# A change to a kernel

A Trainium2 kernel in raw Bass. Each change is traced through the code before it is run; then its result is given, and at the end why.

## The inputs

The reference program's inputs, by name, type and shape:

~~~text
x: float32 [3125, 64]
src: int32 [100000]
dst: int32 [100000]
edge_attr_128: float32 [100000, 128]
edge_attr_64: float32 [100000, 64]
edge_type_32: int32 [100000]
L0_gnn_relation_weight: float32 [32, 64, 64]
L0_gnn_res_w1: float32 [64, 64]
L0_gnn_res_w2: float32 [64, 64]
L2_gnn_W_f: float32 [256, 64]
L2_gnn_b_f: float32 [64]
L2_gnn_W_s: float32 [256, 64]
L2_gnn_b_s: float32 [64]
L3_gnn_W1l: float32 [64, 320]
L3_gnn_b1l: float32 [320]
L3_gnn_W1r: float32 [64, 320]
L3_gnn_b1r: float32 [320]
L3_gnn_att1: float32 [5, 64]
L3_gnn_bias1: float32 [64]
L3_gnn_W2l: float32 [64, 320]
L3_gnn_b2l: float32 [320]
L3_gnn_W2r: float32 [64, 320]
L3_gnn_b2r: float32 [320]
L3_gnn_att2: float32 [5, 64]
L3_gnn_bias2: float32 [64]
L3_gnn_Wfc: float32 [64, 64]
L3_gnn_bfc: float32 [64]
~~~

## The kernel

This version passes the check below. Parts that the changes do not touch are left out, as marked.

~~~python
from contextlib import ExitStack, contextmanager
import concourse.bass as bass
from concourse import mybir
P = 128
N, D = 3125, 64
E = 100000
R = 32
H = 5
HD = H * D
DE = 128
NB = N // 125
NR = P * NB
# ... lines 13 to 17 left out
K = 28
NCH = J // K
CE = 128
CS = 2 * CE
CH = EP // CS
# ... lines 23 to 27 left out
S = NT * TS
# ... lines 29 to 31 left out
EG = 4
CW = P * EG
NC = EP // CW
WN = NB
# ... lines 36 to 39 left out
U = 6
FP = 16
assert LS >= NC + NWIN + 1 and LS % (2 * U) == 0 and NC % 2 == 0
WR = 42
ZC = D + 2
ZH = H * ZC
TR = ZH + D
KC = 12
# ... lines 48 to 51 left out
CR, CQ = 112, J // 112
PN, BP = 4, 8
NP = 1568
# ... lines 55 to 63 left out
class Chain:
    def __init__(self, eng, sem):
        self.eng, self.sem, self.n, self.turn = eng, sem, 0, None
    def count(self):
        return self.n if self.turn is None else self.turn + self.n
    def mark(self, ins):
        self.n += 1
        ins.then_inc(self.sem, 1)
        return self.count()
    def wait(self, at=None):
        self.eng.wait_ge(self.sem, self.count() if at is None else at)
    def link(self, ins):
        self.mark(ins)
        self.wait()
    def begin(self, i, each):
        self.before, self.each, self.turn = self.n, each, i * each
    def end(self, turns):
        assert self.n - self.before == self.each, (self.n - self.before, self.each)
        self.n = self.before + self.each * turns
        self.turn = None
class Space:
# ... lines 85 to 89 left out
    def ps(self, name, shape, dt=f32):
        return self.ctx.enter_context(self.nc.psum_tensor(self.own(name), shape, dt))
    def sem(self, name):
        self.sems.append(self.ctx.enter_context(self.nc.semaphore(self.own(name))))
        return self.sems[-1]
# ... lines 95 to 112 left out
def setup(nc, g, a):
# ... lines 114 to 124 left out
    with phase(nc) as s:
# ... lines 126 to 137 left out
        rows = s.sem("rows")
        zeroed, zeros = s.sem("zeroed"), s.sem("zeros_stored")
        zerof = s.sb("zerof", [P, D])
        with nc.Block() as block:
# ... lines 142 to 166 left out
            def _(v):
# ... lines 168 to 186 left out
                v.wait_ge(rows, 1)
# ... lines 188 to 197 left out
            def _(pe):
# ... lines 199 to 201 left out
                pe.matmul(psR[:, 1, 0:P], ones[:, :], diag[:, 1, :], start=True, stop=True).then_inc(rows, 1)
def gather_columns(pool, table, width, index, stage, buf, c, i, k, done, staged):
    c.link(pool.tensor_copy(stage[:, k, :], index[:, bass.ds((i * 2 + k) * K, K)]))
    pool.sem_inc(staged, 1)
    for j in range(K):
        pool.indirect_dma_start(buf[:, k, j, 0:width] if width == buf.shape[3] else buf[:, k, j, D:2 * D], None,
                                table, bass.IndirectOffsetOnAxis(stage[:, k, j:j + 1], 0)).then_inc(done[k], 16)
def first_tables(nc, g, a):
    g.hpST, g.same = g.pairs.sb("hpST", [P, J], i32), g.pairs.sb("same", [P, NP])
# ... lines 211 to 213 left out
    PT = NP // CR
    with phase(nc) as t:
        w = t.sb("relw", [P, R * D])
        xT = t.sb("xT", [P, 2, P])
        stage = t.sb("stage", [P, 2, R, 2 * D])
# ... lines 219 to 226 left out
        last, last_i = t.sb("last", [CR, CQ]), t.sb("last_i", [CR, CQ], i32)
        upto, pair_i, pair = t.sb("upto", [CR, J]), t.sb("pair_i", [CR, PT + 1], i32), t.sb("pair", [CR, PT + 1])
        column, same = t.sb("column", [CR, PT + 1]), t.sb("same_p", [CR, PT])
# ... lines 230 to 236 left out
        first_i, first = t.sb("first_i", [CH // 7, 7], i32), t.sb("first", [CH // 7, 7])
        ones, iotaI = t.sb("ones", [P, P]), t.sb("iotaI", [P, P], i32)
        diag = t.sb("diag", [CH // 7, 7, CH // 7])
        win, begin = t.sb("win", [P, CH]), t.sb("begin", [P, CH])
# ... lines 241 to 243 left out
        before = t.sb("before", [P, max(SQ, PT) + 1, J], bf16)
# ... lines 245 to 254 left out
        with nc.Block() as block:
            @block.sync
            def _(sp):
# ... lines 258 to 273 left out
                sp.dma_start(g.pair_same.rearrange("(p t) -> p t", p=CR), same[:, :]).then_inc(place_out, 16)
                sp.dma_start(g.pair_group.rearrange("(p t) -> p t", p=CR), pgroup_i[:, :]).then_inc(place_out, 16)
                sp.wait_ge(place_out, 32)
                sp.dma_start(g.same[:, :], g.pair_same.partition_broadcast(P)).then_inc(place_in, 16)
# ... lines 278 to 285 left out
            def _(pool):
# ... lines 287 to 298 left out
                for q in range(SQ):
                    for n, name in enumerate(("src", "dst")):
                        pool.indirect_dma_start(raw[:, n, q, :], None, a[name].rearrange("(c e) -> c e", e=CS),
                                                bass.IndirectOffsetOnAxis(chG_i[:, q:q + 1], 0)).then_inc(got_rows, 16)
                pool.wait_ge(keys_out, 16)
                pool.wait_ge(chosen, 1)
                for t in range(PT):
                    pool.indirect_dma_start(keys[:, t, :], None, g.key_rows,
                                            bass.IndirectOffsetOnAxis(column_i[:, t:t + 1], 0)).then_inc(got_keys, 16)
# ... lines 308 to 312 left out
            def _(pe):
                for b in range(NB):
# ... lines 315 to 319 left out
                    for h in range(2):
                        if b >= 1:
                            pe.wait_ge(half_out[h], b)
                        for q in range(2):
                            end = pe.matmul(psH[:, h, q * 512:(q + 1) * 512], xT[:, b % 2, :],
                                            w[:, (2 * h + q) * 512:(2 * h + q + 1) * 512], start=True, stop=True)
                        end.then_inc(half_made[h], 1)
                    if b == 1:
                        pe.wait_ge(wide, 1)
                        for q in range(7):
                            at = (q % 4) * (CH // 7)
                            end = pe.matmul(psX[:, q // 4, at:at + CH // 7], ones[0:CH // 7, :], diag[:, q, :],
                                            start=True, stop=True)
                        end.then_inc(spread, 1)
                pe.wait_ge(hidden, 1)
                pe.wait_ge(cols, 1)
                for q in range(CQ):
                    end = pe.transpose(psX[:, q // 4, (q % 4) * CR:(q % 4 + 1) * CR], hps[:, q, :], g.ident[0:CR, 0:CR])
                end.then_inc(turned, 1)
# ... lines 339 to 349 left out
            def _(act):
# ... lines 351 to 362 left out
                for b in range(NB):
# ... lines 364 to 372 left out
                    act.dma_start(g.hpx[0:NR * R, :].rearrange("(p b r) c -> p b (r c)", b=NB, r=R)[:, b, :],
                                  stage[:, b % 2].rearrange("p r c -> p (r c)")).then_inc(hpx_out[b % 2], 16)
# ... lines 375 to 379 left out
            def _(v):
# ... lines 381 to 397 left out
                c.link(v.tensor_copy(last[:, :], dst_i[:, :, CE - 1]))
# ... lines 399 to 409 left out
                c.link(v.tensor_tensor(begin[:, :], begin[:, :], win[:, :], ALU.add))
                def chunks(out, bounds, at, rows, n):
                    c.link(v.tensor_tensor(before[0:rows, 0:n, 0:CH], bounds[0:rows, :].unsqueeze(1).to_broadcast([rows, n, CH]),
                                           at[:, :].unsqueeze(2).to_broadcast([rows, n, CH]), ALU.is_le))
                    c.link(v.tensor_reduce(out[:, :], before[0:rows, 0:n, 0:CH], X, ALU.add))
                    c.link(v.tensor_scalar(out[:, :], out[:, :], -1.0, None, ALU.add))
                chunks(chG, begin, stepG, SP, SQ)
# ... lines 417 to 425 left out
                c.mark(v.tensor_tensor(same[:, :], column[:, 1:PT + 1], column[:, 0:PT], ALU.is_equal))
# ... lines 427 to 429 left out
                chunks(chR, begin, stepR, SP, SQ + 1)
# ... lines 431 to 451 left out
                c.link(v.tensor_copy(g.pair_base[:, :], g.pair_rel[:, 0:NP:BP]))
                rel = g.pair_rel[:, :].rearrange("o (b i) -> o b i", i=BP)
                c.mark(v.tensor_tensor(rel, rel, g.pair_base[:, :].unsqueeze(2).to_broadcast([1, NP // BP, BP]), ALU.subtract))
                v.wait_ge(keys_in, 1)
                c.link(v.tensor_tensor(keys[:, :, :], keys[:, :, :], pgroup[:, :].unsqueeze(2).to_broadcast([CR, PT, CE]), ALU.subtract))
# ... lines 457 to 459 left out
                for q in range(CQ):
                    c.mark(v.tensor_copy(g.hpST[:, q:J:CQ], psX[:, q // 4, (q % 4) * CR:(q % 4 + 1) * CR]))
# ... lines 462 to 468 left out
class Tiles:
    GS = 4
    NG = (TS + GS - 1) // GS
    RING = 3
    FIRST = 3
    UNITS = (slice(0, FIRST * GS), slice(FIRST * GS, TS))
    WIDE = TS - FIRST * GS
    def __init__(self, nc, g, s, tiles):
        self.nc, self.g, self.tiles = nc, g, tiles
        self.cols = s.sb("cols", [P, 2, 2, self.WIDE, 2], bf16)
        self.hot = s.sb("hot", [P, 2, 2 * self.WIDE, P, 2], bf16)
        self.tile = s.sb("tile", [P, tiles, NB, TC], bf16)
        self.numbers, self.unit = s.sb("lane_numbers", [P, 2, P], bf16), s.sb("unit", [P, P], bf16)
        self.half = s.sb("half_lane", [P, 2])
# ... lines 483 to 493 stand in the diff
        v.tensor_tensor(self.hot[:, k], self.cols[:, k].rearrange("p w s e -> p (w s) e").unsqueeze(2).to_broadcast([P, 2 * self.WIDE, P, 2]),
                        self.iota[:, :, :].unsqueeze(1).to_broadcast([P, 2 * self.WIDE, P, 2]), ALU.is_equal
                        ).then_inc(self.hot_made[k], 1)
    def dve_begin(self, c, v, lane):
        half = self.half
# ... lines 499 to 503 left out
        v.tensor_copy(self.unit[:, :], self.g.ident[:, :]).then_inc(self.rows_made, 1)
        c.link(v.memset(self.cols[:, :, :, :, :], -1.0))
        v.wait_ge(self.spread, 2)
    def pe_begin(self, pe):
        pe.wait_ge(self.rows_made, 3)
# ... lines 509 to 516 stand in the diff
            pe.wait_ge(self.hot_made[k], tile + 1)
        pe.wait_ge(self.moved, tile * NG + n + 1)
        for j in range(min(GS, TS - n * GS)):
            st = n * GS + j - self.UNITS[k].start
            for e in range(2):
# ... lines 522 to 530 stand in the diff
        act.sem_inc(self.moved, self.RING)
        for k in range(self.tiles):
            act.sem_inc(self.stored[k], 16)
    def move(self, act, i, r, n):
# ... lines 535 to 541 stand in the diff
        tile = i * self.tiles + r
        sp.wait_ge(self.moved, tile * self.NG + (self.NG + self.RING))
        at = bass.ds(tile * P, P) if not isinstance(tile, int) else slice(tile * P, (tile + 1) * P)
        sp.dma_start(self.g.adj[at, :], self.tile[:, r].rearrange("p a c -> p (a c)")).then_inc(self.stored[r], 16)
    def sp_end(self, sp, turns):
        for r in range(self.tiles):
            sp.wait_ge(self.stored[r], (turns + 1) * 16)
def relation_rows(nc, g, a):
    M = NP // BP // NCH
    PC, W = M * BP, BP * CE
    LAST = NCH // 2 - 1
    TB = 3
    UNIT_AT = {0: (0, 1), 3: (1, 0), 5: (1, 1), 7: (2, 0), 10: (2, 1), 12: (3, 0)}
    parts_at = [[divmod(q, Tiles.NG) for q in range(TB * Tiles.NG * n // (2 * M), TB * Tiles.NG * (n + 1) // (2 * M))]
                for n in range(2 * M)]
    assert M * BP * NCH == NP and TB * (NCH // 2) == NT and TB * Tiles.NG % Tiles.RING == 0
    with phase(nc) as s:
        stage, rows = s.sb("stage_i", [P, 2, K], i32), s.sb("rows_s", [P, 2, K, 2 * D])
        locs, near = s.sb("pair_loc", [P, 2, PC * CE], u8), s.sb("near", [P, 2, W], bf16)
# ... lines 561 to 572 stand in the diff
        blocks = g.hpx[0:NR * R, :].rearrange("(n r) c -> r n c", r=PN * R)
        with nc.Block() as block:
            @block.sync
            def _(sp):
                for k in range(2):
                    sp.sem_inc(run_out[k], 16)
                def load_locs(x, k):
                    sp.dma_start(locs[:, k, :], g.pair_locs.rearrange("p e -> (p e)")[bass.ds(x * (PC * CE), PC * CE)].partition_broadcast(P)
                                 ).then_inc(locs_in[k], 16)
                def store_runs(x, k):
                    sp.wait_ge(chained, x * PC + (PC + 17))
                    sp.dma_start(g.dst_runs[:, bass.ds(x * PC, PC), :], run[:, k]).then_inc(run_out[k], 16)
                def turn(i, first, last):
                    for k in range(2):
                        x = i * 2 + k
                        base = nc.values_load_multi_w_load_instructions(
                            g.pair_base[0:1, bass.ds(x * M, M)], engines=[mybir.EngineType.SP], min_val=0, max_val=NR // PN - BP,
                            skip_runtime_bounds_check_because="bounded where the table is made")[1]
                        for m in range(M):
                            n = k * M + m
                            sp.wait_ge(paired, batch(i, n) + 1)
                            sp.dma_start(window[:, n % 2], blocks[:, bass.ds(base[m], BP), 0:D]).then_inc(window_in[n % 2], 16)
                            if m == 2:
                                if not (last and k == 1):
                                    sp.wait_ge(hot_ready, x * M + 1)
                                    load_locs(x + 1, 1 - k)
                            if n == 2 and not first:
                                tiles.store(sp, i - 1, 2)
                            if n == 7:
                                tiles.store(sp, i, 0)
                            if n == 12:
                                tiles.store(sp, i, 1)
                            if m == 4 and not (first and k == 0):
                                store_runs(x - 1, 1 - k)
                load_locs(0, 0)
                turn(0, True, False)
                with sp.Fori(1, LAST) as i:
                    turn(i, False, False)
                turn(LAST, False, True)
                store_runs(NCH - 1, 1)
                tiles.store(sp, LAST, 2)
                tiles.sp_end(sp, NCH // 2)
                for k in range(2):
# ... lines 616 to 630 stand in the diff
                pe.sem_inc(paired, 2)
                with pe.Fori(0, NCH // 2) as i:
                    for n in range(2 * M):
                        k, m = divmod(n, M)
                        rel = nc.values_load_multi_w_load_instructions(
                            g.pair_rel[0:1, bass.ds(batch(i, n) * BP, BP)], engines=[mybir.EngineType.PE], min_val=0, max_val=BP - 1,
# ... lines 637 to 645 stand in the diff
                        for r, part in parts_at[n]:
                            tiles.products(pe, i, r, part)
            @block.scalar
            def _(act):
                for k in range(2):
# ... lines 651 to 656 stand in the diff
                    if m == 0:
                        act.wait_ge(locs_in[k], i * 16 + 16)
                    act.wait_ge(paired, batch(i, n) + 1)
# ... lines 660 to 666 stand in the diff
                            pair_hots(i, n + 1)
                        elif not last:
# ... lines 669 to 685 stand in the diff
            @block.vector
            def _(v):
                c = Chain(v, dve_c)
                v.sem_inc(chained, 16)
                v.wait_ge(numbered, 1)
                v.tensor_copy(lane[:, :], lane_i[:, :]).then_inc(laned, 1)
                v.wait_ge(laned, 1)
                v.memset(run[:, 1, PC - 1, :], 0.0).then_inc(chained, 1)
                tiles.dve_begin(c, v, lane)
                tiles.one_hots(c, v, 0, 0)
                def runs(i, n):
                    k, m = divmod(n, M)
                    if m == 0:
                        v.tensor_copy(same[:, k, :], g.same[:, bass.ds((i * 2 + k) * PC, PC)]).then_inc(told, 1)
                        v.wait_ge(told, i * 2 + k + 1)
                        v.wait_ge(run_out[k], i * 16 + 16)
                    v.wait_ge(paired, batch(i, n) + 3)
                    for j in range(BP):
# ... lines 704 to 710 stand in the diff
                        runs(i, n)
                        if n in UNIT_AT and not (last and UNIT_AT[n][0] == TB):
                            r, half = UNIT_AT[n]
                            tiles.one_hots(c, v, i * TB + r, half)
                before = c.n
                with v.Fori(0, LAST) as i:
                    c.begin(i, len(UNIT_AT))
# ... lines 718 to 721 left out
                c.end(LAST)
                turn(LAST, True)
def relation_scores(nc, g):
    B, HK = 4, K // 2
    TURNS = NCH // B
    with phase(nc) as s:
        dst_z, ef, t = (s.sb(n, [P, B, K, D]) for n in ("dst_z", "ef", "t_z"))
        sc, sj, rows = s.sb("sc", [P, B, K]), s.sb("sj", [P, J]), s.sb("score_r", [CR, CQ, CE])
        psS = s.ps("psS", [P, 2, 512])
# ... lines 731 to 736 left out
        psC, psE = s.ps("psC", [P, 512]), s.ps("psE", [P, 512])
        hot, counted = ([s.sem(f"{n}{k}") for k in range(2)] for n in ("hot", "counted"))
        made, dve, degrees, total, before, sq, sqd = (
            s.sem(n) for n in ("made", "dve", "degrees", "total", "before", "sq", "sqd"))
# ... lines 741 to 751 left out
        with nc.Block() as block:
            @block.sync
            def _(sp):
                with sp.Fori(0, TURNS) as i:
                    for k in range(B):
# ... lines 757 to 760 left out
                        sp.dma_start(t[:, k].rearrange("p j c -> p (j c)"), g.t_rows[:, bass.ds(x * (K * D), K * D)]).then_inc(t_in[k], 16)
                        load_dst(sp, mybir.EngineType.SP, x, k, 0)
                sp.wait_ge(moved, 1)
                sp.dma_start(g.score_rows[0].rearrange("(q r e) -> r q e", q=CQ, e=CE), rows[:, :, :]).then_inc(stored, 16)
# ... lines 765 to 778 left out
            def _(act):
                for k in range(B):
                    load_dst(act, mybir.EngineType.Activation, k, k, HK)
                def turn(i, last):
                    for k in range(B):
                        x = i * B + k
                        act.wait_ge(summed, x + (B + 1))
                        act.activation(ef[:, k], ef[:, k], ACT.Tanh).then_inc(tanh, 1)
                        if not last:
                            load_dst(act, mybir.EngineType.Activation, x + B, k, HK)
                with act.Fori(0, TURNS - 1) as i:
# ... lines 790 to 794 left out
            def _(v):
# ... lines 796 to 805 left out
                def count(i, k):
                    x, h = i * B + k, k % 2
                    v.wait_ge(counted[h], i * (B // 2) + (k // 2 + 1))
                    c.mark(v.tensor_copy(cols[:, h, 0, :], dstP[:, bass.ds(x * K, K)]))
                    c.link(v.tensor_copy(cols[:, h, 1, :], dstB[:, bass.ds(x * K, K)]))
                    v.tensor_tensor(hotP[:, h], cols[:, h, 0, :].unsqueeze(2).to_broadcast([P, K, P]),
                                    iotaB[:, :].unsqueeze(1).to_broadcast([P, K, P]), ALU.is_equal).then_inc(hot[h], 1)
                    v.tensor_tensor(hotB[:, h], cols[:, h, 1, :].unsqueeze(2).to_broadcast([P, K, NB]),
                                    iotaB[:, 0:NB].unsqueeze(1).to_broadcast([P, K, NB]), ALU.is_equal).then_inc(hot[h], 1)
# ... lines 815 to 827 left out
                def turn(i, last):
                    for k in range(B):
                        if k + 1 < B:
                            add(i, k + 1)
                        elif not last:
                            add(i + 1, 0)
                        count(i, k)
                        reduce(i, k)
# ... lines 836 to 845 left out
                for h in range(2):
                    v.wait_ge(turned, h + 1)
                    lo, hi = (0, 4) if h == 0 else (4, CQ)
                    end = v.tensor_copy(rows[:, lo:hi, :], psS[0:CR, h, 0:(hi - lo) * CE].rearrange("r (q e) -> r q e", e=CE))
                end.then_inc(moved, 1)
                deg, cum, tot, start, has = (w[:, n, :] for n in range(5))
                t1, q, cross, end, t2 = (w[:, n, :] for n in range(5, 10))
# ... lines 853 to 887 left out
            def _(pe):
                for h in range(2):
                    pe.sem_inc(counted[h], 1)
                pe.wait_ge(made, 4)
                pe.matmul(psC[:, 0:NB], zero[:, :], zero[:, 0:NB], start=True, stop=False, skip_group_check=True)
                with pe.Fori(0, NCH // 2) as i:
                    for h in range(2):
                        pe.wait_ge(hot[h], i * 2 + 2)
# ... lines 896 to 898 left out
                        last.then_inc(counted[h], 1)
                pe.matmul(psC[:, 0:NB], zero[:, :], zero[:, 0:NB], start=False, stop=True,
                          skip_group_check=True).then_inc(degrees, 1)
                pe.wait_ge(scored, NCH)
                for q in range(CQ):
                    end = pe.transpose(psS[0:CR, q // 4, (q % 4) * CE:(q % 4 + 1) * CE], sj[:, q * CR:(q + 1) * CR], g.ident[:, :])
                    if q in (3, CQ - 1):
                        end.then_inc(turned, 1)
# ... lines 907 to 909 left out
def carry_over(nc, g, s, heads, first, last, out, combine):
# ... lines 911 to 914 left out
    ps = s.ps("ps_carry", [P, 2, P])
    pt = s.ps("ps_carried", [P, 2, D])
    ready, turned, scanned, back, chain = (s.sem(f"carry_{n}") for n in ("ready", "turned", "scanned", "back", "chain"))
    with nc.Block() as block:
# ... lines 919 to 936 left out
        def _(pe):
            pe.transpose(ps[0:heads, 0, :], last, g.ident[:, :])
            pe.transpose(ps[0:heads, 1, :], first, g.ident[:, :]).then_inc(turned, 1)
# ... lines 940 to 943 left out
    for stage, combine in (("max", ALU.max), ("sum", ALU.add)):
# ... lines 945 to 1002 left out
def scan_columns(v, out, data, prev, cont, first, last):
    for f in range(first, last):
        end = v.tensor_tensor_scan(out[:, :, f], cont, data[:, :, f], prev[:, f:f + 1], ALU.mult, ALU.add)
# ... lines 1006 to 1035 left out
    def turn(self, act, i, k):
        act.wait_ge(self.scanned, i * 2 + k + 3)
        act.wait_ge(self.free[k], i + 1)
        act.activation(self.run[:, k], self.sums[:, k].rearrange("p c j -> p j c"), ACT.Copy).then_inc(self.ready, 1)
# ... lines 1040 to 1051 left out
def weighted_sums(nc, g):
    with phase(nc) as s:
        rows, ws = s.sb("rows", [P, 2, K, D]), s.sb("ws", [P, 2, K])
        sums = Sums(g, s, [s.pool_sem(g, k) for k in range(2)])
        flags = s.ps("flags_w", [P, 2, 512])
        got = [s.sem(f"got{k}") for k in range(2)]
        dve_c, weighted, relaid, firsts = s.sem("dve_c"), s.sem("weighted"), s.sem("relaid"), s.sem("firsts")
        zero, zeroed, zeros = s.sb("zero_rows", [P, (EP + NR) * D // P // 16]), s.sem("zeroed"), s.sem("zeros_stored")
        with nc.Block() as block:
            @block.sync
            def _(sp):
                with sp.Fori(0, NCH // 2) as i:
                    for k in range(2):
                        sp.wait_ge(relaid, i * 2 + k + 1)
                        sp.dma_start(rows[:, k].rearrange("p j c -> p (j c)"),
                                     g.x_src[0:EP, :].rearrange("(p j) c -> p (j c)", p=P)[:, bass.ds((i * 2 + k) * (K * D), K * D)]
                                     ).then_inc(got[k], 16)
            @block.vector
            def _(v):
                c = Chain(v, dve_c)
                sums.dve_begin(c, v)
                def weigh(i, k):
                    c.link(v.tensor_copy(ws[:, k, :], g.score[:, 0, bass.ds((i * 2 + k) * K, K)]))
                    v.wait_ge(got[k], i * 16 + 16)
# ... lines 1076 to 1091 left out
                def turn(i, last):
                    weigh(i, 1)
                    scan(i, 0)
                    if not last:
                        weigh(i + 1, 0)
                    scan(i, 1)
# ... lines 1098 to 1109 left out
            def _(act):
# ... lines 1111 to 1117 left out
                def relay(i, k):
# ... lines 1119 to 1123 left out
                    act.activation(sums.msg[:, k], rows[:, k].rearrange("p j c -> p c j"), ACT.Copy).then_inc(relaid, 1)
                def turn(i, last):
                    relay(i, 1)
                    sums.turn(act, i, 0)
                    if not last:
                        relay(i + 1, 0)
                    sums.turn(act, i, 1)
# ... lines 1131 to 1139 left out
class NodeSums:
# ... lines 1141 to 1147 left out
    def ends(self, pool, lo, hi):
        for b in range(lo, hi):
            pool.indirect_dma_start(self.out[:, b, :], None, self.g.scanned,
                                    bass.IndirectOffsetOnAxis(self.g.idxEnd[:, b:b + 1], 0)).then_inc(self.got_e, 16)
    def carries(self, pool):
        pool.wait_ge(self.kept, 16)
        for b in range(NB):
            pool.indirect_dma_start(self.part[:, b, :], None, self.g.carry,
                                    bass.IndirectOffsetOnAxis(self.g.idxCar[:, b:b + 1], 0)).then_inc(self.got_c, 16)
# ... lines 1157 to 1213 left out
        S, nout = len(srcs), out.shape[3]
# ... lines 1215 to 1247 left out
def layernorm(v, c, data, tmp, stat, var_ready, std_ready, at=1):
# ... lines 1249 to 1258 left out
def root(act, stat, var_ready, std_ready, at=1):
    act.wait_ge(var_ready, at)
    act.activation(stat[:, 2, :], stat[:, 1, :], ACT.Sqrt).then_inc(std_ready, 1)
def relation_output(nc, g, a, nbh):
    with phase(nc) as s:
# ... lines 1264 to 1267 left out
        ps = s.ps("psw", [D, 2, D])
# ... lines 1269 to 1308 left out
        self.later, self.last = t.sb("later", [TC, TC]), t.sb("last", [TC, TC])
# ... lines 1310 to 1319 left out
        later, last, mine, equal, cross = self.later, self.last, self.mine, self.equal, self.cross
# ... lines 1321 to 1344 left out
def propagate(nc, g, y, joins, scale, final):
    B = 3
    with phase(nc) as s:
# ... lines 1348 to 1353 left out
        join_in, joined, kept, scaled, low, high, split, got, chain = (
            s.sem("join_in"), s.sem("joined"), s.sem("kept"), s.sem("scaled"), s.sem("low"), s.sem("high"), s.sem("split"), s.pool_sem(g, 0), s.sem("chain"))
        halves = (slice(0, 13), slice(13, NB))
        with nc.Block() as block:
# ... lines 1358 to 1397 left out
            def _(v):
# ... lines 1399 to 1417 left out
                if final:
                    v.wait_ge(got, WD * 16)
                    c.link(v.tensor_tensor(y[:, :, :], y[:, :, :], g.dinv[:, :].unsqueeze(2).to_broadcast([P, NB, D]), ALU.mult))
            @block.scalar
            def _(act):
                for k in range(B):
                    act.sem_inc(stored[k], 16)
                for n, told in ((0, high), (1, low)):
                    for h, at in enumerate(halves):
                        act.wait_ge(scaled, 2 * n + h + 1)
                        act.activation(parts[:, at, n, :], rest[:, at], ACT.Copy).then_inc(told, 1)
# ... lines 1429 to 1446 left out
def add_norm(nc, g, terms, first=None):
# ... lines 1448 to 1462 left out
def put_nodes(nc, g, h):
    with phase(nc) as s:
        put, sent, got = s.sem("put"), s.pool_sem(g, 0), s.pool_sem(g, 1)
# ... lines 1466 to 1501 left out
def gated_convolution(nc, g, a):
    G = 4
    NG = K // G
    SPR = 4
    with phase(nc) as s:
# ... lines 1507 to 1519 left out
        stage = s.sb("stage_i", [P, 2, K], i32)
        both = s.sb("both", [P, 2, K, 2 * D])
# ... lines 1522 to 1525 left out
        gate, core = s.sb("gate", [P, 4, G, D]), s.ps("core", [P, 2, G, D])
# ... lines 1527 to 1529 left out
        two = lambda name: [s.sem(f"{name}{k}") for k in range(2)]
        loaded_s, loaded_e, spread = (two(n) for n in ("starts_in", "ea_in", "spread"))
        got = [s.pool_sem(g, k) for k in range(2)]
        dve_c, pool_c, staged, w_in = s.sem("dve_c"), s.sem("pool_c"), s.sem("staged"), s.sem("w_in")
        turned, both_out, made, logs, low, sig, chained, multiplied = (
# ... lines 1535 to 1537 left out
        with nc.Block() as block:
# ... lines 1539 to 1555 left out
                def turn(i, last):
                    load_edges(i, 0)
                    load_starts(i, 1)
                    load_edges(i, 1)
                    if not last:
                        load_starts(i + 1, 0)
                    sums.store(sp, i, 0)
                    sp.wait_ge(sums.stored[0], i * 16 + 16)
                    sp.sem_inc(sums.free[0], 1)
# ... lines 1565 to 1616 left out
                def turn(i, first):
                    for n in range(2 * NG + 2):
                        if n == 4 and not first:
                            sums.turn(act, i - 1, 1)
                            sums.store(act, i - 1, 1)
                        if n == NG + 5:
                            sums.turn(act, i, 0)
                            act.wait_ge(sums.stored[1], i * 16 + 16)
                            act.sem_inc(sums.free[1], 1)
                        if n < 2 * NG:
                            act.wait_ge(turned, grp(i, 0, n) + ahead)
                            act.wait_ge(made, grp(i, 0, n) + (ahead - 2))
                            act.activation(bothT[:, n % 2], psB[:, n % 2], ACT.Copy).then_inc(both_out, 1)
                        if 1 <= n <= 2 * NG:
                            q = n - 1
                            act.wait_ge(made, grp(i, 0, q) + ahead)
                            if q >= 4:
                                act.wait_ge(low, grp(i, 0, q - 4) + 1)
                            act.activation(la[:, q % 4], psZ[:, q % 4], ACT.Abs).then_inc(chained, 1)
                            act.wait_ge(chained, i * (4 * NG) + 2 * q + 1)
                            act.activation(la[:, q % 4], la[:, q % 4], ACT.Exp, scale=-1.0).then_inc(chained, 1)
                            act.wait_ge(chained, i * (4 * NG) + 2 * q + 2)
                            act.activation(la[:, q % 4], la[:, q % 4], ACT.Ln, bias=1.0).then_inc(logs, 1)
                        if n >= 2:
                            q = n - 2
                            act.wait_ge(low, grp(i, 0, q) + 1)
                            act.activation(gate[:, q % 4], gate[:, q % 4], ACT.Exp).then_inc(sig, 1)
# ... lines 1644 to 1650 left out
            def _(v):
# ... lines 1652 to 1657 left out
                def spread_starts(i, k, part, parts):
# ... lines 1659 to 1662 left out
                    end = scan_columns(v, both[:, k], starts[:, k], both[:, 1 - k, K - 1, 0:D], cont_row,
# ... lines 1664 to 1678 left out
                def turn(i, last):
                    for n in range(2 * NG + 3):
                        if 0 <= n - 1 < SPR:
                            spread_starts(i, 1, n - 1, SPR)
                        if 0 <= n - NG - 1 < SPR and not last:
                            spread_starts(i + 1, 0, n - NG - 1, SPR)
                        if n >= 3:
                            multiply(i, n - 3)
                        if 1 <= n <= 2 * NG:
                            q = n - 1
                            v.wait_ge(logs, grp(i, 0, q) + 1)
                            if q >= 2:
                                v.wait_ge(multiplied, grp(i, 0, q - 2))
                            v.scalar_tensor_tensor(gate[:, q % 4], psZ[:, q % 4, :, 0:D], 0.0, la[:, q % 4, :, 0:D],
                                                   ALU.min, ALU.subtract)
                            v.scalar_tensor_tensor(core[:, q % 2], psZ[:, q % 4, :, D:2 * D], 0.0, la[:, q % 4, :, D:2 * D],
                                                   ALU.max, ALU.add).then_inc(low, 1)
# ... lines 1696 to 1741 left out
def window_steps(g, a, t, psW, psT):
    first_i, first = t.sb("wfirst_i", [NC // 2, 2], i32), t.sb("wfirst", [NC // 2, 2])
    ones, iotaI = t.sb("wones", [P, P]), t.sb("wiotaI", [P, WN], i32)
    diag, begin = t.sb("wdiag", [NC // 2, 2, NC // 2]), t.sb("wbegin", [P, NC])
    chunk_i, step_i = t.sb("wchunk_i", [P, 2, NC // 2], i32), t.sb("wstep_i", [LP, LQ], i32)
    before = t.sb("wbefore", [LP, LQ, NC], bf16)
# ... lines 1748 to 1750 left out
        t.sem(n) for n in ("loaded", "made", "dve", "spread", "wide", "chosen", "rows_in", "ready", "turned", "kept", "back"))
    got = t.pool_sem(g, 2)
# ... lines 1753 to 1824 left out
def edge_tables(g, a, t, psP, psT):
# ... lines 1826 to 1841 left out
    upto_out, upto_in, parted, counted, chosen, rows_in, ready, turned, tab, back = (
        t.sem(n) for n in ("upto_out", "upto_in", "parted", "counted", "chosen", "rows_in", "ready", "turned", "tab", "back"))
    got = t.pool_sem(g, 3)
# ... lines 1845 to 1955 left out
def gat_edges(nc, g, h, selfs):
    G = 2
    NG = KC // G
    SLOTS = 4
    KS = 2 * KC // SLOTS
    GS = KS // G
    with phase(nc) as s:
        stage = s.sb("stage_i", [P, SLOTS, KS], i32)
        rows, near = s.sb("rows_p", [P, SLOTS, KS, TR]), s.sb("near", [3 * WR, KC * CE], bf16)
        parts = s.sb("parts_r", [3 * WR, NWR, ZH], bf16)
        locs, hot = s.sb("locs", [3 * WR, 2, KC * CE], bf16), s.sb("hot_t", [3 * WR, 2, KC * CE], bf16)
# ... lines 1967 to 1970 left out
        two = lambda name: [s.sem(f"{name}{k}") for k in range(2)]
        locs_in, sent, tab_put = (two(n) for n in ("locs_in", "sent", "tab_put"))
        slots = lambda name: [s.sem(f"{name}{k}") for k in range(SLOTS)]
        used, stored, index_in = (slots(n) for n in ("slot_used", "stored", "index_in"))
        got = [s.pool_sem(g, k) for k in range(SLOTS)]
        dve_c, staged, put, parts_in, cleared = (
            s.sem(n) for n in ("dve_c", "staged", "x_put", "parts_in", "cleared"))
        hot_made, made, added, prod, scored, neared = (s.sem(n) for n in ("hot_made", "made", "added", "prod", "scored", "neared"))
# ... lines 1979 to 1987 left out
        with nc.Block() as block:
            @block.sync
            def _(sp):
# ... lines 1991 to 2007 left out
                def load_index(i, k):
                    at = bass.ds(i * (SLOTS * KS) + k * KS, KS)
                    sp.dma_start(stage[:, k, :], g.srcT[:, at]).then_inc(index_in[k], 16)
# ... lines 2011 to 2116 left out
                def turn(i, last):
                    for n in range(2 * NG + 2):
                        if n < 2 * NG:
                            k, m = divmod(n, NG)
                            v.wait_ge(made, grp(i, n) + 2 * NG)
                            slot, at = divmod(n, GS)
                            if at == 0:
                                v.wait_ge(got[slot], i * (16 * KS) + 16 * KS)
                            here = psZ[:, n % 4, :, 0:ZH]
                            v.tensor_tensor(here, here, rows[:, slot, at * G:(at + 1) * G, 0:ZH], ALU.add).then_inc(added, 1)
                        if 1 <= n <= 2 * NG:
                            q = n - 1
                            v.wait_ge(added, grp(i, q))
                            if q % GS == GS - 1:
                                v.sem_inc(used[q // GS], 1)
                            v.wait_ge(scored, grp(i, q))
                            v.scalar_tensor_tensor(lz[:, q % 2], psZ[:, q % 4, :, 0:ZH], 0.0,
                                                   att.unsqueeze(1).to_broadcast([P, G, ZH]), ALU.max, ALU.mult).then_inc(prod, 1)
                        if n >= 2:
                            q = n - 2
                            k, m = divmod(q, NG)
                            v.wait_ge(prod, grp(i, q) + 4)
                            v.tensor_reduce(sc[:, k, m * G:(m + 1) * G, :], lz[:, q % 2].rearrange("p g (h c) -> p g h c", c=ZC),
                                            X, ALU.add).then_inc(scored, 1)
                            if m == NG - 1:
                                v.wait_ge(scored, grp(i, q) + 2)
                                c.link(v.tensor_copy(g.sj[:, :, bass.ds((i * 2 + k) * KC, KC)], sc[:, k].rearrange("p j h -> p h j")))
# ... lines 2144 to 2209 left out
def gat_peaks(nc, g):
    with phase(nc) as s:
# ... lines 2212 to 2215 left out
        chain, found, shifted, copied, exped, kept = (
# ... lines 2217 to 2231 left out
        with nc.Block() as block:
# ... lines 2233 to 2251 left out
            def _(sp):
                rows = lambda t: t.rearrange("(p j) h -> p (j h)", p=P)
# ... lines 2254 to 2258 left out
def gat_sums(nc, g, acc, peak):
    PIECE, AHEAD, OWN = 28, 2, 4
    with phase(nc) as s:
# ... lines 2262 to 2264 left out
        hot = s.ps("hotw", [P, 2, U * EG, WN])
        ps = s.ps("ps_steps", [P, 2, 2, 512])
        two = lambda name: [s.sem(f"{name}{k}") for k in range(2)]
        got_x, stepped = two("x_in"), two("stepped")
        ready, marked, weighed, copied, added, laid = (
# ... lines 2270 to 2308 left out
                def turn(i, first):
                    at = pick(mybir.EngineType.Activation, 0, i * (2 * U))
                    for k in range(2):
                        lay(i * 2 + k, k, at)
                        if first:
                            act.wait_ge(stepped[k], 1)
                        else:
                            copy(i - 1, k)
                        for j in range(OWN, U):
                            load_x(act, k, j, at[k * U + j])
# ... lines 2319 to 2332 left out
                def turn(i):
                    at = pick(mybir.EngineType.Pool, 1, i * (2 * U))
                    for k in range(2):
                        pool.wait_ge(copied, i * 2 + k + 3)
                        for j in range(U):
                            here = acc[:, bass.ds(at[k * U + j], WC)]
                            pool.wait_ge(added, i * (2 * U) + k * U + (j + 2 * U))
                            pool.tensor_tensor(here, here, part[:, k, j * WC:(j + 1) * WC], ALU.add).then_inc(added, 1)
# ... lines 2341 to 2380 left out
                def turn(i, last):
                    for k in range(2):
                        weigh(i, k)
                        if not (last and k == 1):
                            v.wait_ge(weighed, i * 2 + k + 2)
                            mark(i * 2 + k + 1, 1 - k)
# ... lines 2387 to 2391 left out
def gat_output(nc, g, acc, peak, selfs, out):
    with phase(nc) as s:
# ... lines 2394 to 2397 left out
        ps = s.ps("ps_out", [P, 4, 512])
# ... lines 2399 to 2475 left out
def build(nc, a, out):
# ... lines 2477 to 2480 left out
    g.hpx = scratch("hpx", (NR * R, 2 * D))
    g.x_src = scratch("x_src", (JX * P, D))
# ... lines 2483 to 2500 left out
    g.dst_runs, g.t_rows, g.ef_rows = scratch("dst_runs", (P, NP, D)), scratch("t_rows", (P, J * D)), a["ef"]
    with g.ctx:
# ... lines 2503 to 2515 left out
        with phase(nc) as s:
# ... lines 2517 to 2521 left out
            with phase(nc) as t:
                copied = t.sem("copied")
# ... lines 2524 to 2595 left out
~~~

## The check

Each version is built for the chip and then run in the instruction-level simulator with its race detector on. The run must end, and the outputs must be finite and agree with the reference within bounds. A version can fail by a data race, a semaphore race, a deadlock, NaN or inf, wrong values, a read of memory that it has not written, or a refusal by the build. The simulator fills memory that was never written with NaN and refuses most reads of bytes that still belong to an earlier tile.

## Change 1, to the kernel above

~~~diff
--- before.py
+++ after.py
@@ -483,11 +483,11 @@
         self.iota = s.ps("iota_w", [P, P, 2], bf16)
         self.ps = s.ps("psA", [P, self.RING, 512])
         self.rows_made, self.spread = s.sem("rows_made"), s.sem("iota_spread")
-        self.hot_made, self.hot_used = ([s.sem(f"{n}{k}") for k in range(2)] for n in ("hot_made", "hot_used"))
+        self.hot_made = [s.sem(f"hot_made{k}") for k in range(2)]
         self.stored = [s.sem(f"tile_stored{k}") for k in range(tiles)]
         self.counted, self.moved = s.sem("counted"), s.sem("moved")
     def one_hots(self, c, v, tile, k):
-        v.wait_ge(self.hot_used[k], tile + 1)
+        v.wait_ge(self.counted, tile * self.NG + (self.NG if k else self.FIRST))
         n, lo = self.UNITS[k].stop - self.UNITS[k].start, self.UNITS[k].start
         at = bass.ds(tile * TS + lo, n) if not isinstance(tile, int) else slice(tile * TS + lo, tile * TS + lo + n)
         c.link(v.tensor_copy(self.cols[:, k, :, 0:n, :], self.g.colsT[:, :, :, at].rearrange("p w e s -> p w s e")))
@@ -509,8 +509,7 @@
         for e in range(2):
             pe.transpose(self.iota[:, e * (P // 2):(e + 1) * (P // 2), :].rearrange("p w e -> p (w e)"), self.numbers[:, e, :],
                          self.unit[:, :]).then_inc(self.spread, 1)
-        for k in range(2):
-            pe.sem_inc(self.hot_used[k], 1)
+        pe.sem_inc(self.counted, self.NG)
     def products(self, pe, i, r, n):
         NG, GS, k, tile = self.NG, self.GS, int(n >= self.FIRST), i * self.tiles + r
         if n in (0, self.FIRST):
@@ -522,9 +521,6 @@
                 last = pe.matmul(self.bank(r, n)[:, j * TC:(j + 1) * TC], self.hot[:, k, st, :, e],
                                  self.hot[:, k, self.WIDE + st, 0:TC, e], start=e == 0, stop=e == 1)
         last.then_inc(self.counted, 1)
-        if n in (self.FIRST - 1, NG - 1):
-            pe.wait_ge(self.counted, tile * NG + n + 1)
-            pe.sem_inc(self.hot_used[k], 1)
     def bank(self, r, n):
         return self.ps[:, (r * self.NG + n) % self.RING]
     def act_begin(self, act):
@@ -535,7 +531,7 @@
         tile, m = i * self.tiles + r, min(self.GS, TS - n * self.GS)
         if n == 0:
             act.wait_ge(self.stored[r], i * 16 + 16)
-        act.wait_ge(self.counted, tile * self.NG + n + 1)
+        act.wait_ge(self.counted, tile * self.NG + (self.NG + n + 1))
         act.activation(self.tile[:, r, :, n * self.GS * WD:(n * self.GS + m) * WD],
                        self.bank(r, n)[:, 0:m * TC].rearrange("p (s a) -> p a s", a=NB), ACT.Copy).then_inc(self.moved, 1)
     def store(self, sp, i, r):
@@ -561,12 +557,14 @@
         hot, window = s.sb("pair_hot", [P, 2, W]), s.sb("window", [P, 2, BP, D])
         run, same = s.sb("pair_run", [P, 2, PC, D]), s.sb("same_c", [P, 2, PC])
         lane_i, lane = s.sb("lane_i", [P, 1], i32), s.sb("lane", [P, 1])
-        psP = s.ps("psP", [P, 2, BP * D])
+        psP = s.ps("psP", [P, 2, 2, 512])
+        pair_sum = lambda n, j: psP[:, n % 2, j // (BP // 2), j % (BP // 2) * D:(j % (BP // 2) + 1) * D]
         got = [s.pool_sem(g, k) for k in range(2)]
         two = lambda name: [s.sem(f"{name}{k}") for k in range(2)]
         locs_in, window_in, run_out, t_out, x_out = (two(n) for n in ("locs_in", "window_in", "run_out", "t_out", "x_out"))
-        dve_c, copied, staged, numbered, laned, told = (
-            s.sem(n) for n in ("dve_c", "copied", "staged", "numbered", "laned", "told"))
+        index_in = two("index_in")
+        dve_c, staged, numbered, laned, told = (
+            s.sem(n) for n in ("dve_c", "staged", "numbered", "laned", "told"))
         paired, neared, hot_ready, chained = (s.sem(n) for n in ("paired", "neared", "hot_ready", "chained"))
         tiles = Tiles(nc, g, s, TB)
         batch = lambda i, n: i * (2 * M) + n
@@ -616,15 +614,16 @@
                     sp.wait_ge(run_out[k], (NCH // 2 + 1) * 16)
             @block.gpsimd
             def _(pool):
-                c = Chain(pool, copied)
                 pool.iota(lane_i[:, :], pattern=[[1, 1]], base=-1, channel_multiplier=-1).then_inc(numbered, 1)
                 with pool.Fori(0, NCH // 2) as i:
-                    c.begin(i, 2)
                     for k in range(2):
+                        pool.wait_ge(index_in[k], i * 16 + 16)
                         pool.wait_ge(t_out[k], i * 16 + 16)
                         pool.wait_ge(x_out[k], i * 16 + 16)
-                        gather_columns(pool, g.hpx, 2 * D, g.hpST, stage, rows, c, i, k, got, staged)
-                c.end(NCH // 2)
+                        pool.sem_inc(staged, 1)
+                        for j in range(K):
+                            pool.indirect_dma_start(rows[:, k, j, :], None, g.hpx,
+                                                    bass.IndirectOffsetOnAxis(stage[:, k, j:j + 1], 0)).then_inc(got[k], 16)
             @block.tensor
             def _(pe):
                 tiles.pe_begin(pe)
@@ -637,9 +636,10 @@
                             skip_runtime_bounds_check_because="bounded where the table is made")[1]
                         pe.wait_ge(window_in[n % 2], i * (16 * M) + (n // 2 + 1) * 16)
                         pe.wait_ge(hot_ready, batch(i, n) + 1)
-                        pe.wait_ge(chained, batch(i, n) * BP + 9)
                         for j in range(BP):
-                            last = pe.matmul(psP[:, n % 2, j * D:(j + 1) * D], hot[:, n % 2, j * CE:(j + 1) * CE],
+                            if j in (0, BP // 2):
+                                pe.wait_ge(chained, batch(i, n) * BP + (5 + j))
+                            last = pe.matmul(pair_sum(n, j), hot[:, n % 2, j * CE:(j + 1) * CE],
                                              window[:, n % 2, bass.ds(rel[j], 1), :].rearrange("p o c -> p (o c)"),
                                              start=True, stop=True)
                         last.then_inc(paired, 1)
@@ -651,6 +651,8 @@
                     act.sem_inc(t_out[k], 16)
                     act.sem_inc(x_out[k], 16)
                 tiles.act_begin(act)
+                for k in range(2):
+                    act.dma_start(stage[:, k, :], g.hpST[:, k * K:(k + 1) * K]).then_inc(index_in[k], 16)
                 act.wait_ge(laned, 1)
                 def pair_hots(i, n):
                     k, m = divmod(n, M)
@@ -660,7 +662,18 @@
                     act.activation(near[:, n % 2, :], locs[:, k, m * W:(m + 1) * W], ACT.Abs, bias=lane[:, 0:1]).then_inc(neared, 1)
                     act.wait_ge(neared, batch(i, n) + 1)
                     act.activation(hot[:, n % 2, :], near[:, n % 2, :], ACT.Relu, bias=1.0, scale=-1.0).then_inc(hot_ready, 1)
-                def turn(i, last):
+                def load_index(i, k):
+                    act.dma_start(stage[:, k, :], g.hpST[:, bass.ds((i * 2 + k) * K, K)]).then_inc(index_in[k], 16)
+                def store_rows(i, k, last):
+                    x = i * 2 + k
+                    act.wait_ge(got[k], i * (16 * K) + 16 * K)
+                    act.dma_start(g.t_rows.rearrange("p (j c) -> p j c", c=D)[:, bass.ds(x * K, K), :],
+                                  rows[:, k, :, 0:D]).then_inc(t_out[k], 16)
+                    act.dma_start(g.x_src.rearrange("(j p) c -> p j c", p=P)[:, bass.ds(x * K, K), :],
+                                  rows[:, k, :, D:2 * D]).then_inc(x_out[k], 16)
+                    if not last:
+                        load_index(i + 1, k)
+                def turn(i, first, last):
                     for n in range(2 * M):
                         k, m = divmod(n, M)
                         if n + 1 < 2 * M:
@@ -669,17 +682,16 @@
                             pair_hots(i + 1, 0)
                         for r, part in parts_at[n]:
                             tiles.move(act, i, r, part)
-                        if m == M - 1:
-                            x = i * 2 + k
-                            act.wait_ge(got[k], i * (16 * K) + 16 * K)
-                            act.dma_start(g.t_rows.rearrange("p (j c) -> p j c", c=D)[:, bass.ds(x * K, K), :],
-                                          rows[:, k, :, 0:D]).then_inc(t_out[k], 16)
-                            act.dma_start(g.x_src.rearrange("(j p) c -> p j c", p=P)[:, bass.ds(x * K, K), :],
-                                          rows[:, k, :, D:2 * D]).then_inc(x_out[k], 16)
+                        if m == 0 and k == 0 and not first:
+                            store_rows(i - 1, 1, False)
+                        if m == 0 and k == 1:
+                            store_rows(i, 0, last)
                 pair_hots(0, 0)
-                with act.Fori(0, LAST) as i:
-                    turn(i, False)
-                turn(LAST, True)
+                turn(0, True, False)
+                with act.Fori(1, LAST) as i:
+                    turn(i, False, False)
+                turn(LAST, False, True)
+                store_rows(LAST, 1, True)
                 for k in range(2):
                     act.wait_ge(t_out[k], (NCH // 2 + 1) * 16)
                     act.wait_ge(x_out[k], (NCH // 2 + 1) * 16)
@@ -704,7 +716,7 @@
                         at = m * BP + j
                         v.wait_ge(chained, batch(i, n) * BP + (j + 17))
                         v.scalar_tensor_tensor(run[:, k, at, :], run[:, k, at - 1, :] if at else run[:, 1 - k, PC - 1, :],
-                                               same[:, k, at:at + 1], psP[:, n % 2, j * D:(j + 1) * D], ALU.mult,
+                                               same[:, k, at:at + 1], pair_sum(n, j), ALU.mult,
                                                ALU.add).then_inc(chained, 1)
                 def turn(i, last):
                     for n in range(2 * M):
~~~

### Trace

1. The diff, hunk by hunk.
- Tiles init: `hot_used` removed; `one_hots` waits on `counted`.
- `pe_begin`: `counted` is pre-incremented by NG.
- `products`: the PE wait on `counted` and the `hot_used` increment are removed.
- `move`: the `counted` threshold rises by NG.
- `psP` grows from [P,2,512] to [P,2,2,512]; `pair_sum` and `index_in` are added; `copied` is removed.
- Pool: the staging copy goes; the gathers read `stage` after `index_in`.
- PE: the `chained` wait is split over j = 0 and j = 4.
- ACT: DMAs fill `stage` from `g.hpST`; the row stores move into `store_rows`; turn 0 is peeled.
- DVE `runs` reads `pair_sum`.

2. Constants. From `psX[:, q // 4]`, `q in (3, CQ - 1)` and `(4, CQ)`, CQ lies in 5..8. PT = 1568/112 = 14. The assertion needs M·8·NCH = 1568, so M·NCH = 196, with NCH = 4·CQ. CQ = 7 gives J = 784, NCH = 28, M = 7, LAST = 13. This fits `UNIT_AT` reaching n = 12 < 14. TS is not printed, so NG stays symbolic.

3. PSUM space. `psP` is 2·2·512·4 = 8192 bytes, 4 banks. `psA` takes 3 banks. `iota_w` is 128·2·2 = 512 bytes, 1 bank. The total is 8 of 8 banks, 16384 bytes if `iota_w` takes a whole bank. `psP` comes first, then `iota_w`, then `psA`, an order that already kept `psA` on bank boundaries. It fits unless an enclosing scope holds PSUM; those lines of `build` are left out.

4. `counted` against `one_hots`. After group n of tile t, counted = NG + t·NG + n + 1.
- k = 0, tile t: the readers are groups 0..2 of tile t−1, done at NG + (t−1)·NG + 3 = t·NG + 3. The wait is `tile * self.NG + self.FIRST`, the same value.
- k = 1: the last group of tile t−1 gives t·NG + NG, again the wait's value.
- Tile 0: the waits are 3 and NG, met by the pre-increment of NG, since the second unit needs NG > 3.
Can DVE block PE before that increment? `pe_begin` needs only `rows_made` ≥ 3, raised in `dve_begin` ahead of `one_hots`. All increments come from PE. The Trainium skill, "TensorE: Matmul & The Clock Gate", states that matmuls start and end in program order, so the increment on `last` covers the group. The increment of NG at once jumps past the threshold 3, but nothing has read `hot` yet. The removed PE wait served only `hot_used`. `move` waits for t·NG + NG + n + 1, exactly group n.

5. `chained` against the banks. It starts at 16, and the memset makes 17. DVE op j of batch b brings it to 8b + j + 18. Banks `[b % 2, 0]` and `[b % 2, 1]` were last read by batch b−2: j = 0..3 end at 8b + 5, and j = 4..7 end at 8b + 9. PE waits for 8b + 5 at j = 0 and 8b + 9 at j = 4.
- b = 0: waits 5 and 9, met by the initial 16.
- b = 1: waits 13 and 17.
- b = 2: 21 is op 3 of batch 0, and 25 is op 7.
- b = 195: 1565 and 1569, against batch 193 ending at 1544 + 25 = 1569.
While PE writes half 0, DVE reads half 1 of the same parity, which is another bank if `psP` starts on a boundary, as it had to before. Each output is 64 columns at offset (j%4)·64 with `start=True, stop=True`. DVE reads after `paired` ≥ b + 3, all eight matmuls done, through the same `pair_sum`.

6. New DMAs into `stage`. Is the operand legal? `g.hpST` and `stage` are both i32 SBUF tensors, so ACT needs no cast. Partitions sit in dim 0, with 28 elements of 4 bytes per row. `hpST` is written in `first_tables`, an earlier phase. A register offset on an SBUF source appears in `gat_edges`, `g.srcT[:, at]`, only if `srcT` is in SBUF, and its allocation is left out. The Trainium skill does not forbid such an offset. The largest index is `load_index(13, 1)`: 27·28 + 28 = 784 = J, within bounds.

7. Counts of `index_in`. The prologue loads slices 0 and 1, raising each semaphore to 16. `store_rows(i, 0, last)` runs in turns 0..13 and calls `load_index(i + 1, 0)` for i = 0..12. `store_rows(i - 1, 1, False)` runs in turns 1..13 and loads i = 1..13. Each semaphore ends at 14·16 = 224, and Pool's last wait is 13·16 + 16 = 224. One DMA is in flight per semaphore: the next load follows `got[k]`, which follows Pool's wait on the previous load.

8. Overwriting `stage[:, k]`. The load follows `act.wait_ge(got[k], i * (16 * K) + 16 * K)`: 448 at i = 0 and 6272 at i = 13. Can turn i+1's gathers fill that count? They wait for `index_in[k]` ≥ 16(i+2), which is raised only by the load after this wait. So all 28 gathers that read the indices have completed. Gathers into `rows[:, k]` still wait on `t_out[k]` and `x_out[k]` at 16i + 16, which is the pre-increment plus i stores.

9. Deadlock. Pool (i, 0) needs ACT turn i−1 at n = 7. Pool (i, 1) needs ACT turn i at n = 0. ACT turn i at n = 0 needs Pool (i−1, 1), which needs ACT turn i−1 at n = 0 and Pool (i−1, 0). ACT turn i at n = 7 needs Pool (i, 0), which sits behind (i−1, 1). Every dependency points back in time. Each k gets 14 stores, so t_out reaches 240, matching `(NCH // 2 + 1) * 16`. `Fori(1, LAST)` covers turns 1..12, and `i - 1` stays ≥ 0. `staged` is still incremented, and no printed line waits on it.

10. Neighbours on ACT. The prologue DMAs precede `laned` and depend on nothing in this phase. In the peeled turn, `tiles.move(act, 0, ...)` takes integer i, as turn LAST did. The row slices x·28 are unchanged.

11. Weighing. No race, count mismatch or cycle turned up. The residual risks are PSUM being exactly full, the builder's treatment of a register-offset SBUF source, and the simulator's view of the NG jump on `counted`. The riskiest new access is the DMA into `stage[:, k]` over indices the gathers read, closed by `act.wait_ge(got[k], i * (16 * K) + 16 * K)`. The version is expected to pass.

Verdict before the run: it passes the check (chance of passing: 77 in 100).

### Result

The version passed the check. It also gave the right result on a Trainium2 chip.

## Why change 1 passed

A near version failed with a data race:

~~~text
PsumBankConflict: PSUM bank conflict (core 0): PE WRITE(psP) and the earlier DVE READ(psP) both use PSUM bank 0, partitions 0-31, and nothing orders them: the earlier instruction is DVE instruction #110 and engine PE is only synchronized with DVE instructions through #106.
[cut]
~~~

From that version to this one:

~~~diff
--- before.py
+++ after.py
@@ -558,5 +558,6 @@
         run, same = s.sb("pair_run", [P, 2, PC, D]), s.sb("same_c", [P, 2, PC])
         lane_i, lane = s.sb("lane_i", [P, 1], i32), s.sb("lane", [P, 1])
-        psP = s.ps("psP", [P, 2, BP * D])
+        psP = s.ps("psP", [P, 2, 2, 512])
+        pair_sum = lambda n, j: psP[:, n % 2, j // (BP // 2), j % (BP // 2) * D:(j % (BP // 2) + 1) * D]
         got = [s.pool_sem(g, k) for k in range(2)]
         two = lambda name: [s.sem(f"{name}{k}") for k in range(2)]
@@ -639,5 +640,5 @@
                             if j in (0, BP // 2):
                                 pe.wait_ge(chained, batch(i, n) * BP + (5 + j))
-                            last = pe.matmul(psP[:, n % 2, j * D:(j + 1) * D], hot[:, n % 2, j * CE:(j + 1) * CE],
+                            last = pe.matmul(pair_sum(n, j), hot[:, n % 2, j * CE:(j + 1) * CE],
                                              window[:, n % 2, bass.ds(rel[j], 1), :].rearrange("p o c -> p (o c)"),
                                              start=True, stop=True)
@@ -716,5 +717,5 @@
                         v.wait_ge(chained, batch(i, n) * BP + (j + 17))
                         v.scalar_tensor_tensor(run[:, k, at, :], run[:, k, at - 1, :] if at else run[:, 1 - k, PC - 1, :],
-                                               same[:, k, at:at + 1], psP[:, n % 2, j * D:(j + 1) * D], ALU.mult,
+                                               same[:, k, at:at + 1], pair_sum(n, j), ALU.mult,
                                                ALU.add).then_inc(chained, 1)
                 def turn(i, last):
~~~

The most fragile place is the split wait on PE, `pe.wait_ge(chained, batch(i, n) * BP + (5 + j))` at j = 0 and j = 4. For batch b, the j = 0 wait of 8b + 5 covers only DVE ops 0..3 of batch b−2; ops 4..7 may still be reading. This is safe only because `psP` became `[P, 2, 2, 512]` and `pair_sum` indexes `j // (BP // 2)`. Each half is 512 fp32, 2048 bytes, a bank of its own, so PE writes half 0 while DVE reads half 1 elsewhere.

The near version kept `[P, 2, BP * D]`, with all eight outputs of one parity in one bank. The columns are disjoint, but the Trainium skill, "PSUM — Partial Sum Buffer", states that two engines on one bank and quadrant collide even at different addresses. The message agrees: PE's write and DVE's read of `psP` share bank 0, partitions 0-31, and PE is synchronized through #106 while the read is #110. The pair is likely the j = 0 matmul of batch 2, released at 21, against a read among ops 4..7 of batch 0. The kernel before the change had the one-bank layout too, protected by the single wait `batch(i, n) * BP + 9`, which covers all eight reads.

The trace in hindsight. Step 5 decided it: 8b + 5 and 8b + 9 match ops 3 and 7 of batch b−2, and the halves lie in different banks. Step 11 ranked the `stage` DMA as the riskiest access, while the near version failed on the `psP` banks. Steps 2, 3, 4 and 6 rested partly on left-out lines: `J` and `TS`, PSUM held by enclosing scopes, NG > 3, the allocation of `srcT`. The build settles that `psP`, `iota_w` and `psA` fit and that the register-offset SBUF source is accepted. The simulator raised nothing on the NG increment of `counted`, and the chip run gave the right result.

To carry over. When a PE wait guarding a PSUM buffer is split so that part of it is rewritten before all reads by another engine finish, check that each part released early lies in its own 2 KiB bank; disjoint columns in one bank and quadrant still collide.
